# Second-phase (expert FFN) outer loop over the two token halves on the sync and gpsimd queues: hardware loop replaced by Python unrolling, with first-half waits adjusted

A Trainium2 kernel in raw Bass, reviewed for correctness before it was run.

## The reference

~~~python
import numpy as np
import jax
import jax.numpy as jnp
def _softmax(x, axis=-1):
    return jax.nn.softmax(x, axis=axis)
def _gelu(x):
    return jax.nn.gelu(x, approximate=True)
def _silu(x):
    return jax.nn.silu(x)
def _sigmoid(x):
    return jax.nn.sigmoid(x)
def _layernorm(x, axis=-1, eps=1e-05):
    m = jnp.mean(x, axis=axis, keepdims=True)
    v = jnp.var(x, axis=axis, keepdims=True)
    return (x - m) / jnp.sqrt(v + eps)
def _scatter_add(tgt, idx, src, axis=0):
    return tgt.at[idx].add(src)
def _segment_sum(src, seg, n):
    return jax.ops.segment_sum(src, seg, n)
kernel_name = 'mk_seq_postln_d1_jaxref_r4_386a6e'
def setup_inputs(seed: int=0):
    np.random.seed(seed)
    _w = jnp.asarray
    def _L0_attn_setup():
        import jax, jax.numpy as jnp
        import numpy as np
        B, N, D = (2, 1024, 512)
        H, DH, W = (8, 128, 128)
        SCALE = 8.0
        def _l2norm(t):
            return t / jnp.maximum(jnp.linalg.norm(t, axis=-1, keepdims=True), 1e-12)
        key = jax.random.key(seed)
        ks = jax.random.split(key, 5)
        return {'x': jax.random.normal(ks[0], (B, N, D), jnp.float32), 'Wq': jax.random.normal(ks[1], (H * DH, D), jnp.float32) * 0.02, 'Wkv': jax.random.normal(ks[2], (2 * H * DH, D), jnp.float32) * 0.02, 'q_scale': jnp.ones((DH,), jnp.float32), 'k_scale': jnp.ones((DH,), jnp.float32), 'Wg': jax.random.normal(ks[3], (H, D), jnp.float32) * 0.02, 'bg': jnp.zeros((H,), jnp.float32), 'Wo': jax.random.normal(ks[4], (D, H * DH), jnp.float32) * 0.02}
    _L0_attn_in = _L0_attn_setup()
    def _L0_ffn_setup():
        import jax, jax.numpy as jnp
        import numpy as np
        B, S, DIM = (2, 512, 512)
        INTER = 256
        E = 8
        K = 2
        N_SHARED = 1
        ROUTE_SCALE = 1.0
        key = jax.random.key(seed)
        ks = jax.random.split(key, 8)
        s_in = 1.0 / np.sqrt(DIM)
        s_hid = 1.0 / np.sqrt(INTER)
        return {'x': jax.random.normal(ks[0], (B, S, DIM), dtype=jnp.float32), 'gate_w': jax.random.normal(ks[1], (E, DIM), dtype=jnp.float32) * s_in, 'w1': jax.random.normal(ks[2], (E, INTER, DIM), dtype=jnp.float32) * s_in, 'w2': jax.random.normal(ks[3], (E, DIM, INTER), dtype=jnp.float32) * s_hid, 'w3': jax.random.normal(ks[4], (E, INTER, DIM), dtype=jnp.float32) * s_in, 'ws1': jax.random.normal(ks[5], (N_SHARED * INTER, DIM), dtype=jnp.float32) * s_in, 'ws2': jax.random.normal(ks[6], (DIM, N_SHARED * INTER), dtype=jnp.float32) * s_hid, 'ws3': jax.random.normal(ks[7], (N_SHARED * INTER, DIM), dtype=jnp.float32) * s_in}
    _L0_ffn_in = _L0_ffn_setup()
    _d = {'L0_attn_x': _L0_attn_in['x'], 'L0_attn_Wq': _L0_attn_in['Wq'], 'L0_attn_Wkv': _L0_attn_in['Wkv'], 'L0_attn_q_scale': _L0_attn_in['q_scale'], 'L0_attn_k_scale': _L0_attn_in['k_scale'], 'L0_attn_Wg': _L0_attn_in['Wg'], 'L0_attn_bg': _L0_attn_in['bg'], 'L0_attn_Wo': _L0_attn_in['Wo'], 'L0_ffn_gate_w': _L0_ffn_in['gate_w'], 'L0_ffn_w1': _L0_ffn_in['w1'], 'L0_ffn_w2': _L0_ffn_in['w2'], 'L0_ffn_w3': _L0_ffn_in['w3'], 'L0_ffn_ws1': _L0_ffn_in['ws1'], 'L0_ffn_ws2': _L0_ffn_in['ws2'], 'L0_ffn_ws3': _L0_ffn_in['ws3']}
    _x0 = _d['L0_attn_x']
    _d['L0_attn_x'] = jax.random.normal(jax.random.fold_in(jax.random.key(seed), 1), (4, 1024, 512), dtype=_x0.dtype)
    del _x0
    return _d
def reference(L0_attn_x, L0_attn_Wq, L0_attn_Wkv, L0_attn_q_scale, L0_attn_k_scale, L0_attn_Wg, L0_attn_bg, L0_attn_Wo, L0_ffn_gate_w, L0_ffn_w1, L0_ffn_w2, L0_ffn_w3, L0_ffn_ws1, L0_ffn_ws2, L0_ffn_ws3):
    def _L0_attn_ref(x, Wq, Wkv, q_scale, k_scale, Wg, bg, Wo):
        import jax, jax.numpy as jnp
        import numpy as np
        B, N, D = (2, 1024, 512)
        H, DH, W = (8, 128, 128)
        SCALE = 8.0
        def _l2norm(t):
            return t / jnp.maximum(jnp.linalg.norm(t, axis=-1, keepdims=True), 1e-12)
        b, n, _ = x.shape
        inner = H * DH
        q = (x @ Wq.T).reshape(b, n, H, DH).transpose(0, 2, 1, 3)
        kv = x @ Wkv.T
        k = kv[..., :inner].reshape(b, n, H, DH).transpose(0, 2, 1, 3)
        v = kv[..., inner:].reshape(b, n, H, DH).transpose(0, 2, 1, 3)
        q = _l2norm(q) * q_scale
        k = _l2norm(k) * k_scale
        nb = n // W
        qb = q.reshape(b, H, nb, W, DH)
        kb = k.reshape(b, H, nb, W, DH)
        vb = v.reshape(b, H, nb, W, DH)
        def look_around(t):
            prev = jnp.concatenate([jnp.zeros_like(t[:, :, :1]), t[:, :, :-1]], axis=2)
            return jnp.concatenate([prev, t], axis=3)
        kw, vw = (look_around(kb), look_around(vb))
        pos = jnp.arange(n).reshape(nb, W)
        pos_prev = jnp.concatenate([jnp.full((1, W), -1), pos[:-1]], axis=0)
        posk = jnp.concatenate([pos_prev, pos], axis=1)
        dist = pos[:, :, None] - posk[:, None, :]
        mask = (posk[:, None, :] >= 0) & (dist >= 0) & (dist <= W)
        sim = jnp.einsum('bhnid,bhnjd->bhnij', qb * SCALE, kw)
        sim = jnp.where(mask, sim, jnp.finfo(sim.dtype).min)
        attn = jax.nn.softmax(sim, axis=-1)
        o = jnp.einsum('bhnij,bhnjd->bhnid', attn, vw).reshape(b, H, n, DH)
        gates = jax.nn.sigmoid(jnp.einsum('bnd,hd->bhn', x, Wg) + bg[None, :, None])
        o = o * gates[..., None]
        o = o.transpose(0, 2, 1, 3).reshape(b, n, inner)
        return o @ Wo.T
    def _L0_ffn_ref(x, gate_w, w1, w2, w3, ws1, ws2, ws3):
        import jax, jax.numpy as jnp
        import numpy as np
        B, S, DIM = (2, 512, 512)
        INTER = 256
        E = 8
        K = 2
        N_SHARED = 1
        ROUTE_SCALE = 1.0
        shape = x.shape
        xf = x.reshape(-1, DIM)
        scores = jax.nn.softmax(xf @ gate_w.T, axis=-1)
        weights, idx = jax.lax.top_k(scores, K)
        weights = weights * ROUTE_SCALE
        h = jnp.einsum('td,eid->eti', xf, w1)
        g = jax.nn.silu(h) * jnp.einsum('td,eid->eti', xf, w3)
        eo = jnp.einsum('eti,edi->etd', g, w2)
        comb = jnp.einsum('tke,tk->te', jax.nn.one_hot(idx, E, dtype=xf.dtype), weights)
        y = jnp.einsum('etd,te->td', eo, comb)
        z = jax.nn.silu(xf @ ws1.T) * (xf @ ws3.T) @ ws2.T
        return (y + z).reshape(shape)
    x = L0_attn_x
    x = _layernorm(x + _L0_attn_ref(x, L0_attn_Wq, L0_attn_Wkv, L0_attn_q_scale, L0_attn_k_scale, L0_attn_Wg, L0_attn_bg, L0_attn_Wo), axis=-1)
    x = _layernorm(x + _L0_ffn_ref(x, L0_ffn_gate_w, L0_ffn_w1, L0_ffn_w2, L0_ffn_w3, L0_ffn_ws1, L0_ffn_ws2, L0_ffn_ws3), axis=-1)
    return x
_drawn_inputs = setup_inputs
def setup_inputs(seed=0):
    import zlib
    import numpy as np
    out = dict(_drawn_inputs(seed))
    spreads = {'L0_attn_q_scale': (1.0, 0.6), 'L0_attn_k_scale': (1.0, 0.6), 'L0_attn_bg': (0.0, 0.8)}
    factors = {'L0_attn_Wq': 2.705, 'L0_attn_Wg': 5.837}
    for name, (base, spread) in spreads.items():
        noise = np.random.default_rng([zlib.crc32(name.encode()), seed]).standard_normal(out[name].shape)
        drawn = base * np.exp(spread * noise) if base else spread * noise
        out[name] = jnp.asarray(drawn.astype(out[name].dtype))
    for name, factor in factors.items():
        out[name] = (out[name] * factor).astype(out[name].dtype)
    return out
~~~

## The kernel before

This version passed the check below.

Parts that the change does not touch are left out, as marked.

~~~python
from contextlib import ExitStack
import concourse.bass as bass
from concourse import mybir
ALU = mybir.AluOpType
ACT = mybir.ActivationFunctionType
F32 = mybir.dt.float32
F32R = mybir.dt.float32r
AX_X = mybir.AxisListType.X
P = 128
D = 512
DC = D // P
H = 8
T = 4096
NT = T // P
BLOCKS = 8
E = 8
U = E + 1
I = 256
IC = I // P
EPS = 1e-5
BIG = 1e38
GRP = 512
HPG = GRP // P
HALVES = 2
HT = NT // HALVES
GT = GRP // P
NG = HT // GT
def block_kernel(nc, x, xT, wqkvT, woT, wgT, bg, qs, ks, gateT, w13T, w2T, out):
    x2_d = nc.dram_tensor("x2_d", [T, D], F32, kind="Internal").ap()
    x2h_d = nc.dram_tensor("x2h_d", [P, DC, T], F32, kind="Internal").ap()
    x2l_d = nc.dram_tensor("x2l_d", [P, DC, T], F32, kind="Internal").ap()
    with ExitStack() as ctx:
        def sem(name):
            return ctx.enter_context(nc.semaphore(name))
        def sbuf(stack, name, shape, dt=F32):
            return stack.enter_context(nc.sbuf_tensor(name, shape, dt))
        bank = [ctx.enter_context(nc.psum_tensor(f"bank{i}", [P, GRP], F32)) for i in range(8)]
# ... lines 38 to 96 left out
        sb = ExitStack()
        fh = sbuf(sb, "fh", [P, 2, DC + IC, GRP], F32R)
        fl = sbuf(sb, "fl", [P, 2, DC + IC, GRP], F32R)
        fs = sbuf(sb, "fs", [P, DC + IC, GRP])
        bh = sbuf(sb, "bh", [P, DC, HT * P], F32R)
        bl = sbuf(sb, "bl", [P, DC, HT * P], F32R)
        yy = sbuf(sb, "yy", [P, HT, D])
        sil = sbuf(sb, "sil", [P, IC, GRP])
        gg = sbuf(sb, "gg", [P, IC, GRP])
        gh = sbuf(sb, "gh", [P, 2, IC, GRP], F32R)
        gl = sbuf(sb, "gl", [P, 2, IC, GRP], F32R)
        oo = sbuf(sb, "oo", [P, 2, D])
        sb.close()
        small_in = sem("small_in")
        consts = sem("consts")
        kv_clear = sem("kv_clear")
        ident0 = sem("ident0")
        w_in = [sem(f"w_in{i}") for i in range(4)]
        w_hi = sem("w_hi")
        w_lo = sem("w_lo")
        wg_split = sem("wg_split")
        qks_s = sem("qks_s")
        xt_in = [sem(f"xt_in{i}") for i in range(2)]
        xr_in = [sem(f"xr_in{i}") for i in range(2)]
        x_hi = sem("x_hi")
        x_lo = sem("x_lo")
        proj = sem("proj")
        sq_s = sem("sq_s")
        ss_s = sem("ss_s")
        ssmax_s = sem("ssmax_s")
        rn_s = sem("rn_s")
        scaled = sem("scaled")
        z_read = sem("z_read")
        ez_s = sem("ez_s")
        v_s = sem("v_s")
        tr_s = sem("tr_s")
        trev = sem("trev")
        sim_s = sem("sim_s")
        mask_s = sem("mask_s")
        masked = sem("masked")
        nmx_s = sem("nmx_s")
        exp_s = sem("exp_s")
        gden_s = sem("gden_s")
        gs_s = sem("gs_s")
        pn_s = sem("pn_s")
        pt_s = sem("pt_s")
        ptev = sem("ptev")
        pv_s = sem("pv_s")
        o_hi = sem("o_hi")
        o_lo = sem("o_lo")
        wo_s = sem("wo_s")
        res_s = sem("res_s")
        bn_s = sem("bn_s")
        mv_s = sem("mv_s")
        ve_s = sem("ve_s")
        rstd_s = sem("rstd_s")
        x2_s = sem("x2_s")
        x2t_s = sem("x2t_s")
        x2_hi = sem("x2_hi")
        x2_lo = sem("x2_lo")
        lg_s = sem("lg_s")
        lg_read = sem("lg_read")
        x2_out = [sem(f"x2_out{i}") for i in range(2)]
        x2h_out = sem("x2h_out")
        x2l_out = sem("x2l_out")
        rt = sem("rt")
        rt_exp = sem("rt_exp")
        comb_s = sem("comb_s")
        f_in = sem("f_in")
        f_split = sem("f_split")
        b_in = sem("b_in")
        y_in = sem("y_in")
        h_s = sem("h_s")
        sil_s = sem("sil_s")
        gg_s = sem("gg_s")
        g_hi = sem("g_hi")
        g_lo = sem("g_lo")
        eo_s = sem("eo_s")
        y_s = sem("y_s")
        fbn = sem("fbn")
        fmv = sem("fmv")
        fve = sem("fve")
        frs = sem("frs")
        o_s = sem("o_s")
        o_out = [sem(f"o_out{i}") for i in range(2)]
        turns = {e.engine: sem(f"turns{n}") for n, e in enumerate((nc.sync, nc.gpsimd, nc.vector))}
        block = ctx.enter_context(nc.Block())
        QKV_COLS = [0, H * P, GRP, H * P + GRP, None, 2 * H * P, 2 * H * P + GRP]
        NW = 8
        def in_steps(eng, step):
            step(0, 0)
            step(1, 1)
            with eng.Fori(1, NT // 2) as i:
                step(2 * i, 0, middle=True)
                step(2 * i + 1, 1, middle=True)
            step(NT, 0)
            step(NT + 1, 1)
        def settled(eng):
            eng.sem_inc(turns[eng.engine], 1)
        def stages(s, middle):
            return (middle or s < NT), (middle or 1 <= s <= NT), (middle or s >= 2)
        @block.sync
        def _(sp):
            sp.dma_start(xt[:, 0, :, :], xT[:, 0:P].rearrange("(c p) n -> p c n", p=P)).then_inc(xt_in[0], 16)
            for n in range(NW):
                if n >= 4:
                    sp.wait_ge(w_lo, n - 3)
                if n < 6:
                    c0 = [0, H * P, GRP, H * P + GRP, 2 * H * P, 2 * H * P + GRP][n]
                    src = wqkvT[:, c0:c0 + GRP].rearrange("(c p) n -> p c n", p=P)
                else:
                    src = woT[(n - 6) * HPG * P:(n - 5) * HPG * P, :].rearrange("(c p) n -> p c n", p=P)
                sp.dma_start(stage[n % 4], src).then_inc(w_in[n % 4], 16)
            def step(s, par, middle=False):
                proj_on, attn_on, out_on = stages(s, middle)
                if middle or s + 1 < NT:
                    if middle or s >= 1:
                        sp.wait_ge(x_lo, s)
                        settled(sp)
                    sp.dma_start(xt[:, 1 - par, :, :],
                                 xT[:, bass.ds((s + 1) * P, P)].rearrange("(c p) n -> p c n", p=P))\
                      .then_inc(xt_in[1 - par], 16)
                if out_on:
                    w = s - 2
                    sp.wait_ge(x2_s, w + 1)
                    settled(sp)
                    sp.dma_start(x2_d[bass.ds(w * P, P), :], xr[:, par, :]).then_inc(x2_out[par], 16)
                if proj_on:
                    if middle or s >= 2:
                        sp.wait_ge(x2_out[par], 16 * (s // 2) if not middle else 8 * (s - par))
                        settled(sp)
                        sp.wait_ge(x2t_s, s - 1)
                        settled(sp)
                    sp.dma_start(xr[:, par, :], x[bass.ds(s * P, P), :]).then_inc(xr_in[par], 16)
                if out_on:
                    sp.wait_ge(x2_hi, w + 1)
                    settled(sp)
                    sp.dma_start(x2h_d[:, :, bass.ds(w * P, P)], x2h[:, :, :].bitcast(F32)).then_inc(x2h_out, 16)
                    sp.wait_ge(x2_lo, w + 1)
                    settled(sp)
                    sp.dma_start(x2l_d[:, :, bass.ds(w * P, P)], x2l[:, :, :].bitcast(F32)).then_inc(x2l_out, 16)
            in_steps(sp, step)
            for q in x2_out:
                sp.wait_ge(q, 16 * NT // 2)
            sp.wait_ge(x2h_out, 16 * NT)
            sp.wait_ge(x2l_out, 16 * NT)
            sp.wait_ge(comb_s, 1)
            def weights(h, e, n):
                if n is not None:
                    sp.wait_ge(f_split, 2 * n)
                    settled(sp)
                sp.dma_start(fs[:, 0:DC, :], w13T[bass.ds(e, 1), :, :].rearrange("a (c p) n -> p (a c) n", p=P))\
                  .then_inc(f_in, 16)
                sp.dma_start(fs[:, DC:DC + IC, :], w2T[bass.ds(e, 1), :, :].rearrange("a (c p) n -> p (a c) n", p=P))\
                  .then_inc(f_in, 16)
            with sp.Fori(0, HALVES) as h:
                sp.wait_ge(f_split, 2 * U * h)
                settled(sp)
                weights(h, 0, None)
                sp.wait_ge(eo_s, NT * U // 2 * h)
                settled(sp)
                for part, dst in ((x2h_d, bh), (x2l_d, bl)):
                    sp.dma_start(dst[:, :, :].bitcast(F32), part[:, :, bass.ds(h * HT * P, HT * P)])\
                      .then_inc(b_in, 16)
                sp.wait_ge(o_s, HT * h)
                settled(sp)
                sp.dma_start(yy[:, :, :], x2_d[bass.ds(h * HT * P, HT * P), :].rearrange("(t p) n -> p t n", p=P))\
                  .then_inc(y_in, 16)
                with sp.Fori(1, U) as e:
                    weights(h, e, U * h + e)
                for t in range(HT):
                    sp.wait_ge(o_s, HT * h + t + 1)
                    settled(sp)
                    sp.dma_start(out[bass.ds(h * HT * P + t * P, P), :], oo[:, t % 2, :]).then_inc(o_out[t % 2], 16)
            for q in o_out:
                sp.wait_ge(q, 16 * NT // 2)
        @block.gpsimd
        def _(pool):
            pool.memset(ident[:, :], 0.0).then_inc(ident0, 1)
            pool.memset(nhalf[:, :], -0.5).then_inc(consts, 1)
            pool.memset(mask[:, :, :, :], 0.0).then_inc(ident0, 1)
            pool.memset(prevm[:, :], 0.0).then_inc(ident0, 1)
            pool.memset(flag[:, :], 0.0).then_inc(ident0, 1)
            pool.memset(comb[:, :, E:U], 1.0).then_inc(consts, 1)
            pool.iota(rev[:, :, :], pattern=[[0, NT], [-1, E]], base=E, channel_multiplier=0,
                      allow_small_or_imprecise_dtypes=True).then_inc(consts, 1)
            pool.wait_ge(ident0, 4)
            pool.affine_select(out=ident[:, :], in_=ident[:, :], compare_op=ALU.not_equal, fill=1.0, base=0,
                               pattern=[[-1, P]], channel_multiplier=1).then_inc(consts, 1)
            for slot in range(2):
                m = mask[:, slot, slot, :]
                pool.affine_select(out=m, in_=m, compare_op=ALU.is_ge, fill=-BIG, base=0,
                                   pattern=[[-1, P]], channel_multiplier=1).then_inc(consts, 1)
            for m in (mask[:, 1, 0, :], prevm[:, :]):
                pool.affine_select(out=m, in_=m, compare_op=ALU.is_ge, fill=-BIG, base=0,
                                   pattern=[[1, P]], channel_multiplier=-1).then_inc(consts, 1)
            for i in range(0, NT // 2, BLOCKS // 2):
                pool.memset(flag[:, i:i + 1], -BIG).then_inc(consts, 1)
            def split_x(s, par, first=False):
                pool.wait_ge(xt_in[par], 8 * (s - par) + 16)
                if not first:
                    pool.wait_ge(proj, 7 * (s - 1))
                settled(pool)
                pool.tensor_copy(xh[:, par, :, :], xt[:, par, :, :]).then_inc(x_hi, 1)
                pool.wait_ge(x_hi, s + 1)
                pool.tensor_tensor(xl[:, par, :, :], xt[:, par, :, :], xh[:, par, :, :].bitcast(F32), ALU.subtract)\
                    .then_inc(x_lo, 1)
            def power(n):
                pool.wait_ge(ssmax_s, n + 1)
                pool.wait_ge(scaled, n)
                pool.tensor_tensor(rnorm[:, :], ssmax[:, :], nhalf[:, :], ALU.pow).then_inc(rn_s, 1)
            def power0(n):
                pool.wait_ge(ssmax_s, n + 1)
                pool.tensor_tensor(rnorm[:, :], ssmax[:, :], nhalf[:, :], ALU.pow).then_inc(rn_s, 1)
            def normalise(u, g):
                pool.wait_ge(gs_s, 2 * u + g + 1)
                pool.wait_ge(exp_s, 2 * u + g + 1)
                pool.tensor_tensor(pp[:, g * HPG:(g + 1) * HPG, :], pp[:, g * HPG:(g + 1) * HPG, :],
                                   gs[:, g * HPG:(g + 1) * HPG].unsqueeze(2).to_broadcast([P, HPG, 2 * P]),
                                   ALU.mult).then_inc(pn_s, 1)
            def step(s, par, middle=False):
                proj_on, attn_on, out_on = stages(s, middle)
                if out_on:
                    pool.wait_ge(ve_s, s - 1)
                    pool.tensor_tensor(rstd[:, :], vareps[:, :], nhalf[:, 0:1], ALU.pow).then_inc(rstd_s, 1)
                if proj_on:
                    for j in range(3):
                        if j == 0 and not middle and s == 0:
                            power0(0)
                        else:
                            power(4 * s + j)
                if attn_on:
                    normalise(s - 1, 0)
                if proj_on:
                    power(4 * s + 3)
                if attn_on:
                    normalise(s - 1, 1)
                if middle or s + 1 < NT:
                    split_x(s + 1, 1 - par, first=(not middle and s == 0))
            split_x(0, 0, first=True)
            in_steps(pool, step)
            def split_w(h, e, slot, last_use):
                n = U * h + e
                pool.wait_ge(f_in, 32 * n + 32)
                pool.wait_ge(eo_s, last_use)
                settled(pool)
                pool.tensor_copy(fh[:, slot, :, :], fs[:, :, :]).then_inc(f_split, 1)
                pool.wait_ge(f_split, 2 * n + 1)
                pool.tensor_tensor(fl[:, slot, :, :], fs[:, :, :], fh[:, slot, :, :].bitcast(F32), ALU.subtract)\
                    .then_inc(f_split, 1)
            with pool.Fori(0, HALVES) as h:
                split_w(h, 0, 0, HT * U * h)
                split_w(h, 1, 1, HT * U * h)
                with pool.Fori(1, U // 2) as i:
                    for k in range(2):
                        split_w(h, 2 * i + k, k, HT * (U * h + 2 * i + k - 1))
                split_w(h, U - 1, 0, HT * (U * h + U - 2))
                for t in range(HT):
                    pool.wait_ge(fve, HT * h + t + 1)
                    pool.tensor_tensor(rstd[:, :], vareps[:, :], nhalf[:, 0:1], ALU.pow).then_inc(frs, 1)
        @block.scalar
        def _(act):
            act.dma_start(wgs[:, 0, :, :], wgT.rearrange("(c p) n -> p c n", p=P)).then_inc(small_in, 16)
            act.dma_start(wgs[:, 1, :, :], gateT.rearrange("(c p) n -> p c n", p=P)).then_inc(small_in, 16)
            act.dma_start(bgb[:, :], bg.partition_broadcast(P)).then_inc(small_in, 16)
            act.dma_start(qks[:, :], qs.rearrange("(p a) -> p a", a=1)).then_inc(small_in, 16)
            act.dma_start(ksc[:, :], ks.rearrange("(p a) -> p a", a=1)).then_inc(small_in, 16)
            act.wait_ge(small_in, 80)
            act.activation(wgh[:, :, :, :], wgs[:, :, :, :], ACT.Copy).then_inc(wg_split, 1)
            for n in range(NW):
                act.wait_ge(w_in[n % 4], 16 * (n // 4 + 1))
                if n < 6:
                    c0 = [0, H * P, GRP, H * P + GRP, 2 * H * P, 2 * H * P + GRP][n]
                    dst = wh[:, :, c0:c0 + GRP]
                else:
                    dst = woh[:, (n - 6) * HPG:(n - 5) * HPG, :]
                act.activation(dst, stage[n % 4], ACT.Copy).then_inc(w_hi, 1)
            def squares(s, j, n, first=False):
                act.wait_ge(proj, 7 * s + j + 1)
                if not first:
                    act.wait_ge(ss_s, n)
                act.activation(sq[:, :], psA[j % 2][:, :], ACT.Square).then_inc(sq_s, 1)
            def heads_T(u, g, par, middle):
                act.wait_ge(tr_s, 4 * u + 2 * g + 1)
                if middle or u >= 1:
                    act.wait_ge(sim_s, 4 * (u - 1) + 2 * g + 2)
                act.activation(qT[:, g * HPG:(g + 1) * HPG, :], psT[0][:, :], ACT.Copy, scale=qks[:, 0:1])\
                   .then_inc(trev, 1)
                act.wait_ge(tr_s, 4 * u + 2 * g + 2)
                act.activation(kT[:, par, g * HPG:(g + 1) * HPG, :], psT[1][:, :], ACT.Copy).then_inc(trev, 1)
            def exps(u, g):
                act.wait_ge(nmx_s, 2 * u + g + 1)
                for h in range(g * HPG, (g + 1) * HPG):
                    ins = act.activation(pp[:, h, :], pp[:, h, :], ACT.Exp, bias=nmx[:, h:h + 1],
                                         accum_out=esum[:, h:h + 1])
                ins.then_inc(exp_s, 1)
            def p_T(u, g, first):
                for b in range(2):
                    act.wait_ge(pt_s, 4 * u + 2 * g + b + 1)
                    if b == 0 and not first:
                        act.wait_ge(pv_s, 2 * u + g)
                    act.activation(pT[:, 2 * b:2 * b + 2, :], psT[b][:, :], ACT.Copy).then_inc(ptev, 1)
            def o_high(u, g, first):
                act.wait_ge(pv_s, 2 * u + g + 1)
                if not first:
                    act.wait_ge(wo_s, u)
                act.activation(oh[:, g * HPG:(g + 1) * HPG, :], psO[:, :], ACT.Copy).then_inc(o_hi, 1)
            def v_copy(s, g, par, wait):
                act.wait_ge(proj, 7 * s + 6 + g)
                if wait:
                    act.wait_ge(pv_s, 2 * (s - 1) + g + 1)
                act.activation(vv[:, par, g * HPG:(g + 1) * HPG, :], psA[1 - g][:, :] if False else psV[g], ACT.Copy)\
                   .then_inc(v_s, 1)
            psV = [psA[1][:, :], psA[0][:, :]]
            def step(s, par, middle=False):
                proj_on, attn_on, out_on = stages(s, middle)
                u, w = s - 1, s - 2
                first = not middle and s == 0
                u_first = not middle and s == 1
                if attn_on:
                    heads_T(u, 0, 1 - par, middle)
                if proj_on:
                    squares(s, 0, 4 * s, first=first)
                if attn_on:
                    heads_T(u, 1, 1 - par, middle)
                if proj_on:
                    squares(s, 1, 4 * s + 1)
                    squares(s, 2, 4 * s + 2)
                if attn_on:
                    exps(u, 0)
                if proj_on:
                    squares(s, 3, 4 * s + 3)
                if attn_on:
                    exps(u, 1)
                if attn_on:
                    p_T(u, 0, u_first)
                    o_high(u, 0, u_first)
                if proj_on:
                    v_copy(s, 0, par, attn_on)
                if attn_on:
                    p_T(u, 1, False)
                if out_on:
                    act.wait_ge(x2t_s, w + 1)
                    if middle or w >= 1:
                        act.wait_ge(x2h_out, 16 * w)
                        act.wait_ge(lg_s, w)
                    act.activation(x2h[:, :, :], psT[0][:, :], ACT.Copy).then_inc(x2_hi, 1)
                if attn_on:
                    o_high(u, 1, u_first)
                if proj_on:
                    v_copy(s, 1, par, attn_on)
                    act.wait_ge(z_read, s + 1)
                    if attn_on:
                        act.wait_ge(gden_s, 2 * s)
                    act.activation(ez[:, :], zb[:, :], ACT.Exp, scale=-1.0).then_inc(ez_s, 1)
                if out_on:
                    act.wait_ge(lg_s, w + 1)
                    act.activation(logits[:, bass.ds(w, 1), :], psY2(w), ACT.Copy).then_inc(lg_read, 1)
            def psY2(w):
                return psA[1][:, 0:E].unsqueeze(1)
            in_steps(act, step)
            act.wait_ge(rt, 2)
            act.activation(r_b, r_a, ACT.Exp).then_inc(rt_exp, 1)
            act.wait_ge(comb_s, 1)
            def group(n, g, gp, first=False):
                N = NG * n + g
                for m in range(IC):
                    act.wait_ge(h_s, 4 * N + 2 * m + 1)
                    if not first:
                        act.wait_ge(gg_s, 2 * (N - 1) + m + 1)
                    act.activation(sil[:, m, :], bank[2 * m][:, :], ACT.Silu).then_inc(sil_s, 1)
                for m in range(IC):
                    act.wait_ge(gg_s, 2 * N + m + 1)
                    if m == 0 and not (first or g == 1 and first is None):
                        act.wait_ge(eo_s, GT * (N - 1))
                    act.activation(gh[:, gp, m, :], gg[:, m, :], ACT.Copy).then_inc(g_hi, 1)
            group(0, 0, 0, first=True)
            for g in range(1, NG):
                group(0, g, g % 2)
            with act.Fori(1, HALVES * U) as n:
                for g in range(NG):
                    group(n, g, g % 2)
        @block.tensor
        def _(pe):
            pe.wait_ge(consts, 12)
            pe.wait_ge(wg_split, 2)
            def project(s, j, par, first):
                b = psA[1] if j == 5 else psA[0] if j == 6 else psA[j % 2]
                if j == 0:
                    pe.wait_ge(x_lo, s + 1)
                    if not first:
                        pe.wait_ge(v_s, 2 * s)
                if j == 1 and not first:
                    pe.wait_ge(v_s, 2 * s)
                if j == 1 and first is None:
                    pe.wait_ge(lg_read, s - 2)
                if j in (2, 3):
                    pe.wait_ge(scaled, 4 * s + j - 1)
                if j == 4:
                    pe.wait_ge(scaled, 4 * s + 3)
                if j == 5:
                    pe.wait_ge(scaled, 4 * s + 4)
                if j == 6:
                    pe.wait_ge(z_read, s + 1)
                if not isinstance(s, int) or s > 0:
                    pass
                elif j != 4:
                    pe.wait_ge(w_lo, [1, 2, 3, 4, 0, 5, 6][j])
                for c in range(DC):
                    if j == 4:
                        prods = ((xh, wgh), (xh, wgl), (xl, wgh), (xl, wgl))
                        outp = b[:, 0:H]
                    else:
                        prods = ((xh, wh), (xh, wl), (xl, wh))
                        outp = b[:, :]
                    for k, (a, wt) in enumerate(prods):
                        rhs = wt[:, 0, c, :] if j == 4 else wt[:, c, QKV_COLS[j]:QKV_COLS[j] + GRP]
                        mm = pe.matmul(outp, a[:, par, c, :], rhs, start=(c == 0 and k == 0),
                                       stop=(c == DC - 1 and k == len(prods) - 1))
                mm.then_inc(proj, 1)
            def turn_qk(u, g, first):
                for b in range(2):
                    pe.wait_ge(scaled, 4 * u + 2 * g + b + 1)
                    if g == 1:
                        pe.wait_ge(trev, 4 * u + b + 1)
                    elif b == 0 and first is None:
                        pe.wait_ge(x2_lo, u - 1)
                        pe.wait_ge(ptev, 4 * u)
# ... lines 525 to 540 left out
            def turn_p(u, g):
                pe.wait_ge(pn_s, 2 * u + g + 1)
                for b in range(2):
                    if g == 0:
                        pe.wait_ge(trev, 4 * u + 3 + b)
                    else:
                        pe.wait_ge(ptev, 4 * u + 1 + b)
                    for hh in range(2):
# ... lines 549 to 562 left out
            def project_out(w, first):
                pe.wait_ge(o_lo, 2 * w + 2)
                if not first:
                    pe.wait_ge(res_s, w)
                else:
                    pe.wait_ge(w_lo, NW)
                for h in range(H):
# ... lines 570 to 573 left out
            def turn_x2(w, par):
                pe.wait_ge(x2_s, w + 1)
                pe.wait_ge(ptev, 4 * w + 8) if False else None
                for c in range(DC):
                    mm = pe.transpose(psT[0][:, c * P:(c + 1) * P], xr[:, par, c * P:(c + 1) * P], ident[:, :])
# ... lines 579 to 586 left out
            def step(s, par, middle=False):
# ... lines 588 to 591 left out
                w_first = not middle and s == 2
                lg_before = None if (middle or s >= 3) else first
                if middle and par == 0:
                    pass
                if attn_on:
                    turn_qk(u, 0, None if (middle or s >= 3) else u_first)
                if out_on:
                    project_out(w, w_first)
# ... lines 600 to 635 left out
            def hidden(n, g, slot, first=False):
                N = NG * n + g
                if g == 0:
                    pe.wait_ge(f_split, 2 * n + 2)
                for m in range(IC):
                    for k in range(2):
                        if not first:
                            if k == 0:
                                pe.wait_ge(sil_s, 2 * (N - 1) + m + 1)
                            else:
                                pe.wait_ge(gg_s, 2 * (N - 1) + m + 1)
                        cols = k * I + m * P
# ... lines 648 to 654 left out
            def expert_out(n, g, slot, gp, first=False):
                N = NG * n + g
                pe.wait_ge(g_lo, 2 * N + 2)
                for t in range(GT):
# ... lines 659 to 661 left out
                    for m in range(IC):
                        for a, b in ((gh, fh), (gh, fl), (gl, fh)):
                            mm = pe.matmul(bank[4 + t][:, :], a[:, gp, m, t * P:(t + 1) * P], b[:, slot, DC + m, :],
                                           start=(q == 0), stop=(q == 3 * IC - 1))
                            q += 1
                    mm.then_inc(eo_s, 1)
            def unit(n, slot, before, first=False):
                for g in range(NG):
                    hidden(n, g, slot, first=first and g == 0)
                    if g == 0:
                        if before:
                            expert_out(n - 1, NG - 1, 1 - slot, (NG - 1) % 2)
                    else:
                        expert_out(n, g - 1, slot, (g - 1) % 2, first=first and g == 1)
            def half(n0, first):
                unit(n0, 0, False, first=first)
                with pe.Fori(0, (U - 1) // 2) as i:
                    unit(n0 + 2 * i + 1, 1, True)
                    unit(n0 + 2 * i + 2, 0, True)
# ... lines 681 to 685 left out
        def _(dve):
# ... lines 687 to 692 left out
            for n in range(NW):
                dve.wait_ge(w_hi, n + 1)
                if n < 6:
                    c0 = [0, H * P, GRP, H * P + GRP, 2 * H * P, 2 * H * P + GRP][n]
                    hi, lo = wh[:, :, c0:c0 + GRP], wl[:, :, c0:c0 + GRP]
                else:
                    hi, lo = (q[:, (n - 6) * HPG:(n - 5) * HPG, :] for q in (woh, wol))
                dve.tensor_tensor(lo, stage[n % 4], hi.bitcast(F32), ALU.subtract).then_inc(w_lo, 1)
# ... lines 701 to 705 left out
            def sums(s, j, first=False):
# ... lines 707 to 713 left out
                if not first:
                    dve.wait_ge(rn_s, n)
                dve.tensor_scalar(ssmax[:, :], ssum[:, :], 1e-24, None, ALU.max).then_inc(ssmax_s, 1)
            def scale(s, j, attn_on):
                n = 4 * s + j
# ... lines 719 to 724 left out
            def mask_max(u, g, upar, first):
                for b in range(2):
                    dve.wait_ge(sim_s, 4 * u + 2 * g + b + 1)
                    if b == 0 and not first:
                        dve.wait_ge(pt_s, 4 * (u - 1) + 2 * g + 2)
                        dve.wait_ge(exp_s, 2 * (u - 1) + g + 1)
                    settled(dve)
                    for hh in range(2):
                        h = g * HPG + 2 * b + hh
# ... lines 734 to 737 left out
                dve.wait_ge(masked, 8 * u + 4 * g + 4)
                dve.tensor_scalar(nmx[:, g * HPG:(g + 1) * HPG], mx[:, g * HPG:(g + 1) * HPG], -1.0, None, ALU.mult)\
                   .then_inc(nmx_s, 1)
            def gate_scale(u, g, first):
# ... lines 742 to 756 left out
            def layernorm_stats(src, n, bn, m, v, prev):
                dve.bn_stats(bn6[:, :], src).then_inc(bn, 1)
                dve.wait_ge(bn, n + 1)
                settled(dve)
                dve.bn_aggr(mv[:, :], bn6[:, :]).then_inc(m, 1)
                dve.wait_ge(m, n + 1)
                if prev:
                    dve.wait_ge(prev, n)
                dve.tensor_scalar(vareps[:, :], mv[:, 1:2], EPS, None, ALU.add).then_inc(v, 1)
            def step(s, par, middle=False):
                proj_on, attn_on, out_on = stages(s, middle)
# ... lines 768 to 771 left out
                if attn_on and par == 1:
                    if not u_first:
                        dve.wait_ge(masked, 8 * u)
                    i = 0 if not middle else (s - 1) // 2
                if out_on:
                    dve.wait_ge(wo_s, w + 1)
                    dve.wait_ge(xr_in[par], 8 * (w - par) + 16)
                    dve.tensor_tensor(xr[:, par, :], psY[:, :], xr[:, par, :], ALU.add).then_inc(res_s, 1)
                    dve.wait_ge(res_s, w + 1)
                    layernorm_stats(xr[:, par, :], w, bn_s, mv_s, ve_s, None if w_first else rstd_s)
                if proj_on:
                    sums(s, 0, first)
# ... lines 784 to 850 left out
            def products(n, g, gp, first=False):
                N = NG * n + g
# ... lines 853 to 862 left out
            def add_out(h, n, e, g):
                N = NG * n + g
                for t in range(GT):
                    dve.wait_ge(eo_s, GT * N + t + 1)
                    tile = GT * g + t
                    dve.scalar_tensor_tensor(out=yy[:, tile, :], in0=bank[4 + t][:, :],
# ... lines 869 to 871 left out
            def comb_at(h, tile, e):
                return comb_flat[:, bass.ds((h * HT + tile) * U + e, 1)]
            def last_norm(h, n, t):
                q = HT * h + t
                dve.wait_ge(y_s, NG * GT * n + t + 1)
                dve.bn_stats(bn6[:, :], yy[:, t, :]).then_inc(fbn, 1)
                dve.wait_ge(fbn, q + 1)
                settled(dve)
                dve.bn_aggr(mv[:, :], bn6[:, :]).then_inc(fmv, 1)
                dve.wait_ge(fmv, q + 1)
                dve.tensor_scalar(vareps[:, :], mv[:, 1:2], EPS, None, ALU.add).then_inc(fve, 1)
                dve.wait_ge(frs, q + 1)
                if h > 0 or t >= 2:
                    dve.wait_ge(o_out[t % 2], 16 * (HT * h // 2 + t // 2))
                dve.tensor_scalar(oo[:, t % 2, :], yy[:, t, :], mv[:, 0:1], rstd[:, 0:1], ALU.subtract, ALU.mult)\
                   .then_inc(o_s, 1)
            def unit(h, n, e, before, last=False, first=False):
                for g in range(NG):
                    products(n, g, g % 2, first=first and g == 0)
                    if g == 0:
                        if before:
                            add_out(h, n - 1, e - 1, NG - 1)
                    else:
                        add_out(h, n, e, g - 1)
            for h in range(HALVES):
                n0 = U * h
                dve.wait_ge(y_in, 16 * (h + 1))
                unit(h, n0, 0, False, first=(h == 0))
                with dve.Fori(0, (U - 1) // 2) as i:
                    unit(h, n0 + 2 * i + 1, 2 * i + 1, True)
                    unit(h, n0 + 2 * i + 2, 2 * i + 2, True)
                add_out(h, n0 + U - 1, U - 1, NG - 1)
                for t in range(HT):
                    last_norm(h, n0 + U - 1, t)
def in_steps_dve(dve, step, mask, prevm, flag, masked, mask_s):
    def set_mask(s, i, first=False):
        if not first:
            dve.wait_ge(masked, 8 * (s - 1))
        dve.tensor_scalar(mask[:, 0, 1, :], prevm[:, :], flag[:, bass.ds(i, 1)], None, ALU.add).then_inc(mask_s, 1)
        dve.wait_ge(mask_s, i + 1)
    step(0, 0)
    set_mask(1, 0, first=True)
    step(1, 1)
    with dve.Fori(1, NT // 2) as i:
        step(2 * i, 0, middle=True)
        set_mask(2 * i + 1, i)
# ... lines 918 to 920 left out
_INS = ["x", "xT", "wqkvT", "woT", "wgT", "bg", "qs", "ks", "gateT", "w13T", "w2T"]
def kernel(**inputs):
    import numpy as _np
    import concourse.bacc as _bacc
    from concourse import mybir as _mybir
    from concourse.bass_utils import run_bass_kernel_spmd as _run
    a = {k: _np.asarray(v) for k, v in inputs.items()}
    x = a["L0_attn_x"].reshape(T, D)
    w13 = _np.concatenate([_np.concatenate([a["L0_ffn_w1"], a["L0_ffn_w3"]], axis=1),
                           _np.concatenate([a["L0_ffn_ws1"], a["L0_ffn_ws3"]], axis=0)[None]], axis=0)
    w2 = _np.concatenate([a["L0_ffn_w2"], a["L0_ffn_ws2"][None]], axis=0)
    laid = {
        "x": x,
# ... lines 934 to 946 left out
    for name in _INS:
        arr = _np.ascontiguousarray(laid[name])
        arrays[f"in_{name}"] = arr
        args.append(nc.dram_tensor(f"in_{name}", arr.shape, _mybir.dt.from_np(arr.dtype), kind="ExternalInput").ap())
    out = nc.dram_tensor("out_0", (T, D), F32, kind="ExternalOutput").ap()
# ... lines 952 to 955 left out
~~~

## The change

The FFN phase runs twice, once per half of the tokens, and the sync and gpsimd programs drove those two passes with a hardware `Fori(0, HALVES)`. This version unrolls that outer loop in Python, as the vector program already does, so `h` becomes a constant and only the loop over experts stays in hardware. Waits that were trivially true in the first half (threshold 0) are no longer emitted. The second half's waits become immediates, and two `settled` bumps after them go away.

~~~diff
--- before.py
+++ after.py
@@ -248,19 +248,17 @@
                 sp.dma_start(fs[:, 0:DC, :], w13T[bass.ds(e, 1), :, :].rearrange("a (c p) n -> p (a c) n", p=P))\
                   .then_inc(f_in, 16)
                 sp.dma_start(fs[:, DC:DC + IC, :], w2T[bass.ds(e, 1), :, :].rearrange("a (c p) n -> p (a c) n", p=P))\
                   .then_inc(f_in, 16)
-            with sp.Fori(0, HALVES) as h:
-                sp.wait_ge(f_split, 2 * U * h)
-                settled(sp)
-                weights(h, 0, None)
-                sp.wait_ge(eo_s, NT * U // 2 * h)
-                settled(sp)
+            for h in range(HALVES):
+                weights(h, 0, U * h if h else None)
+                if h:
+                    sp.wait_ge(eo_s, HT * U * h)
                 for part, dst in ((x2h_d, bh), (x2l_d, bl)):
                     sp.dma_start(dst[:, :, :].bitcast(F32), part[:, :, bass.ds(h * HT * P, HT * P)])\
                       .then_inc(b_in, 16)
-                sp.wait_ge(o_s, HT * h)
-                settled(sp)
+                if h:
+                    sp.wait_ge(o_s, HT * h)
                 sp.dma_start(yy[:, :, :], x2_d[bass.ds(h * HT * P, HT * P), :].rearrange("(t p) n -> p t n", p=P))\
                   .then_inc(y_in, 16)
                 with sp.Fori(1, U) as e:
                     weights(h, e, U * h + e)
@@ -337,17 +335,18 @@
             in_steps(pool, step)
             def split_w(h, e, slot, last_use):
                 n = U * h + e
                 pool.wait_ge(f_in, 32 * n + 32)
-                pool.wait_ge(eo_s, last_use)
+                if last_use is not None:
+                    pool.wait_ge(eo_s, last_use)
                 settled(pool)
                 pool.tensor_copy(fh[:, slot, :, :], fs[:, :, :]).then_inc(f_split, 1)
                 pool.wait_ge(f_split, 2 * n + 1)
                 pool.tensor_tensor(fl[:, slot, :, :], fs[:, :, :], fh[:, slot, :, :].bitcast(F32), ALU.subtract)\
                     .then_inc(f_split, 1)
-            with pool.Fori(0, HALVES) as h:
-                split_w(h, 0, 0, HT * U * h)
-                split_w(h, 1, 1, HT * U * h)
+            for h in range(HALVES):
+                split_w(h, 0, 0, HT * U * h if h else None)
+                split_w(h, 1, 1, HT * U * h if h else None)
                 with pool.Fori(1, U // 2) as i:
                     for k in range(2):
                         split_w(h, 2 * i + k, k, HT * (U * h + 2 * i + k - 1))
                 split_w(h, U - 1, 0, HT * (U * h + U - 2))
~~~

## The check

The check is the build for the chip, then a run in the instruction-level simulator with its race detector on. The run must end, and the outputs must be finite and agree with the reference within bounds. The ways it can end:

A. it passes
B. a data race: two accesses to the same memory (SBUF, PSUM or DRAM) that nothing orders, a PSUM bank conflict among them
C. a semaphore race: a wait that different increments can meet, or an increment or clear that is not ordered with a wait and can change what the wait sees
D. deadlock or hang: instructions wait on each other for ever, whether the build finds the cycle, the simulator stops, or the run times out
E. NaN or inf turns up in an output or on the way
F. wrong values: finite, but they differ from the reference by more than the check allows
G. a read of memory that was never written or still holds another tile's data, or an access out of bounds
H. the build refuses the kernel: no space, an operand or instruction that the hardware rules do not allow, or a check of the builder such as low-precision accumulation
I. the chip stops the program with an error

## The review, before the run

The edit touches only the sync and gpsimd programs of the FFN phase. The questions are whether any threshold changed, whether a dropped wait or `settled` carried ordering, and whether the code still builds with `h` as an integer.

**Thresholds, with U=9, HT=16, NT=32, NG=GT=4.**
- `eo_s` rises GT·NG = 16 per expert, so 144 per half. The old `NT * U // 2 * h` is 144 at h=1, and so is the new `HT * U * h`.
- `f_split` rises 2 per expert. The old outer wait was `2 * U * h` = 18. The new call `weights(h, 0, U * h if h else None)` waits `2 * n` = 18 and still calls `settled`.
- `f_in` rises 32 per expert, and `32 * n + 32` is unchanged. The next `weights` goes out only after both split steps of the previous expert, so `fs` is not overwritten early.
- `b_in`, `y_in`, `o_out`, `fve` and `frs` keep their number and order of increments.

**`fh`/`fl` slots.** Experts 0 and 1 of half 1 wait for `eo_s` ≥ 144, past the last use of slot 0 (expert 8, at 144) and slot 1 (expert 7, at 128). Inside, `pool.Fori(1, U // 2)` runs i=1..3, covering experts 2 to 7. Expert 2 of half 0 waits for 16, the end of expert 0. Expert 8 waits `HT * (U * h + U - 2)` = 112, the end of expert 6. All are as before.

**Waits dropped at h=0.** They were `>= 0` on `f_split`, `eo_s` and `o_s`, which need no increment. Pool's first write of `fh`, which may overlie first-phase memory, is still ordered by `f_in`. That semaphore is raised by DMAs issued after `sp.wait_ge(comb_s, 1)`.

**`settled` removed at h=1.** The waits on `eo_s` and `o_s` before the reloads of `bh`, `bl` and `yy` now stand alone. They are also redundant. Sync has just gone through `sp.wait_ge(o_s, HT * h + t + 1)` with `settled` up to 16. The o_s chain is `eo_s` → `add_out` → `y_s` → `bn_stats` → `oo`, so it follows PE's last read of `bh`/`bl` and DVE's last read of `yy`. The old contents are dead.

**`settled` removed at h=0.** This place deserves the least trust. Sync now runs the waits on `x2_out`, `x2h_out`, `x2l_out` and `comb_s` straight into the `fs`, `bh`, `bl` and `yy` DMAs. Before, a `settled` bump stood between them. If the race detector credited a wait only to the next instruction, the later DMAs would look unordered with first-phase accesses. Two facts speak for the bare waits. The startup loop uses `sp.wait_ge(w_lo, n - 3)` directly before `sp.dma_start(stage[n % 4], src)` with no bump, and that version passed. The Trainium skill's DMA page says a DMA's semaphore wait happens on the issuing sequencer before dispatch, so every later DMA of that queue inherits it. `turns` is never waited on, so fewer increments starve nobody.

**Deadlock.** Sync's order is unchanged: first weights, activations, `yy`, remaining weights, outputs. Pool's order is unchanged too. PE needs `f_split` 2 and `b_in`, neither of which now waits on anything new.

**Build.** `bass.ds` with integers already occurs in `step(0, 0)` and `weights(h, 0, ...)`. A hardware loop inside a Python loop already occurs in DVE's `for h in range(HALVES)`. `U * h + e` becomes `0 + e` at h=0; DVE's `n0 + 2 * i + 1` with n0=0 has the same form. The unrolled DMAs are now static: `bh` is [128, 4, 2048] in 8 KiB runs, far below the descriptor limit. Register use falls.

**Addresses and numerics.** Slices `h * HT * P` give rows 0 and 2048, as before. No arithmetic changes, and no read of unwritten memory is introduced.

Chances: A 0.83, B 0.06, C 0.03, D 0.03, E 0.005, F 0.01, G 0.005, H 0.025, I 0.005.

Forecast: A

## The result

The version passed the check.

## Which parts matter

Each of these was run through the same check:

- the change without its part at lines 252 to 257 (from `with sp.Fori(0, HALVES) as h:`) of the kernel before: was refused by the build ("ValueError: Cannot take boolean of RuntimeValue at compile time! Try & or | instead /   line 953, in kernel: block_kernel(nc, *args, out) /   line 198, in block_kernel: @block.sync")
- the change without its part at lines 261 to 262 (from `sp.wait_ge(o_s, HT * h)`) of the kernel before: passed the check

## Why

The version passed. The review's arithmetic and the two part-removal runs explain most of why.

**The loop form and the `if h` tests belong together.** With the part at lines 252 to 257 undone, sync's outer loop is `sp.Fori(0, HALVES)` again, while the later `if h:` before `sp.wait_ge(o_s, HT * h)` remains. The build refused that: "Cannot take boolean of RuntimeValue at compile time!", in `@block.sync`. In the full change `h` is a Python integer, so `if h:` and `U * h if h else None` are decided while the kernel is built. The refusal says nothing against the old `Fori` form with its unconditional waits, which passed as the version before. Pool's `HT * U * h if h else None` needs its Python loop in the same way by reading. Reverting pool alone was not run.

**Waits dropped at h = 0.** Each had threshold 0, so it ordered nothing. Pool's first split is held by `pool.wait_ge(f_in, 32 * n + 32)`. That is raised by loads that sync issues after `sp.wait_ge(comb_s, 1)`.

**Second-half reloads.** `HT * U * h` is 16·9·1 = 144, and the old `NT * U // 2 * h` is also 144. Before them sync has passed `sp.wait_ge(o_s, HT * h + t + 1)` up to 16. Each `o_s` step follows the normalisation of a tile, which waits `y_s`, and `add_out` waits `eo_s`. If `add_out` raises `y_s`, as the names suggest (its last lines are left out), the explicit `eo_s` and `o_s` waits restate an order that sync already has.

The run that restored lines 261 to 262 of the kernel before, `sp.wait_ge(o_s, HT * h)` and its `settled(sp)`, also passed. At that place the zero wait and the bump can be present or absent for this check.

**The staging buffer `fs`.** `weights(h, 0, U * h if h else None)` waits `f_split` ≥ 18 in the second half, as the old explicit wait did. The two loads of one expert share `f_in`. The next pair goes out only after both splits, so `f_in` ≥ 32n + 32 means that both loads of expert n have landed. The Trainium skill's page on DMA bandwidth and descriptors warns about transfers in flight that share a semaphore; here the wait covers the full sum.

**Slots of `fh` and `fl`.** Expert 8 of the first half waits 16·7 = 112, the end of expert 6, and in the second half 16·16 = 256. These expressions did not change.

**Slips that would break it (not run).** If `n` in `split_w` lost its `U * h`, the second half's first split would wait for 32 instead of 320. That count is long since reached, so pool could split `fs` before the new weights arrived. If the inner call passed `e` instead of `U * h + e`, sync's `f_split` waits would be already met in the second half, and `fs` could be overwritten while pool reads it.

**Not settled.** No run isolates pool's part, the `eo_s` wait without its bump, or the purpose of `settled`. Some waits of the tensor and vector programs are among the lines left out.

## On a chip

The Trainium skill's DMA page says that a DMA's semaphore wait happens on the issuing sequencer before dispatch, which supports the bare waits before the reloads on a chip as well. Whether the removed `settled` increments matter for timing or ordering on hardware is not decided by anything shown.

## The review in hindsight

The forecast was right. The deciding step was to find the one real loss, the removed `settled` bumps, and to answer it at both places: at h = 0 by the startup loop, where `sp.wait_ge(w_lo, n - 3)` stands directly before a DMA in a version that passed, and at h = 1 by the `o_s` chain that makes the reload waits redundant. The run that put the `o_s` wait and its bump back also passed, so at that place the bump makes no difference to this check.

Two small points remain. "`turns` is never waited on" holds for the printed lines, but parts of the kernel are left out, so it should have been limited to them. The build paragraph checked that integers are accepted where `h` is used. It did not say that `if h:` is legal only because the enclosing loop became a Python loop, which is what the refused run shows.

## What to carry to other kernels

When a hardware loop is unrolled in Python, look for tests such as `if h:` on its index: they build only if the index is a Python integer where the test is evaluated, so undoing the loop here means undoing its tests too. Recompute each threshold for every value of the index, and treat a wait for 0 as no ordering at all. For DMAs that share a semaphore, check that the wait covers the full sum and that no later transfer can add to it early.
